# A change to a kernel

A Trainium2 kernel in raw Bass. Each change is traced through the code before it is run; then its result is given, and at the end why.

## The inputs

The reference program's inputs, by name, type and shape:

~~~text
x: float32 [4, 512, 512]
ctx_1024: float32 [4, 512, 256]
L0_attn_w_atten: float32 [1536, 512]
L0_attn_w_proj: float32 [512, 512]
L0_xattn_Wq: float32 [128, 256]
L0_xattn_bq: float32 [128]
L0_xattn_Wk: float32 [128, 256]
L0_xattn_bk: float32 [128]
L0_ffn_W_router: float32 [512, 8]
L0_ffn_We_gate: float32 [8, 512, 352]
L0_ffn_We_up: float32 [8, 512, 352]
L0_ffn_We_down: float32 [8, 352, 512]
L0_ffn_Ws_gate: float32 [512, 704]
L0_ffn_Ws_up: float32 [512, 704]
L0_ffn_Ws_down: float32 [704, 512]
~~~

## The kernel

This version passes the check below. Parts that the changes do not touch are left out, as marked.

~~~python
from contextlib import ExitStack
import numpy as np
import concourse.bass as bass
from concourse import mybir
P = 128
F32 = mybir.dt.float32
F32R = mybir.dt.float32r
I32 = mybir.dt.int32
ALU = mybir.AluOpType
ACT = mybir.ActivationFunctionType
AX_X = mybir.AxisListType.X
BATCHES, TOKENS, DIM = 4, 512, 512
CTX = 256
HEADS, HDIM = 16, 32
EXPERTS, EDIM = 8, 352
# ... lines 16 to 18 left out
TILES = BATCHES * TT
CC = DIM // P
GROUPS = HEADS * HDIM // P
GH = P // HDIM
STEPS = GROUPS * TT
# ... lines 24 to 27 left out
SLOT_COLS = ROUTED_TILES + 2
GU_SIZE, D_SIZE = SLOTS * 2 * DIM * EDIM, SLOTS * EDIM * DIM
EXP_LAG, INVERT_LAG, TURN_LAG, WEIGH_LAG = 1, 2, 3, 4
HCHUNKS = [(f * P, min(P, EDIM - f * P)) for f in range((EDIM + P - 1) // P)]
NF = len(HCHUNKS)
EPS = 1e-5
SCALE = float(HDIM) ** -0.5
MASKED = -1e30
LOWEST = -3e38
PLACES = STEPS * GH
FFN_PLACE = BATCHES * PLACES + 4
QUERIES, KEYS = (-1, -1, 1, 1), (3, 5, 7, 7)
# ... lines 40 to 46 stand in the diff
SAME_VALUE_COPIES = (13, 16, 24, 26)
# ... lines 48 to 61 stand in the diff
    energy=(12, 13, 15, 16), energy_max=(12, 13, 15, 16), energy_exp=(14, 15, 16, 21), energy_divide=(15, 18, 21, 25),
    attention_turn=(32, 34, 34, 35), attention_copy=(33, 34, 35, 35),
    second_stats=(23, 31, 31, 32), second_variance=(33,), second_scale=(36, 37, 40, 41), second_turn=(40, 41, 42, 43),
# ... lines 65 to 71 stand in the diff
    project=((16, 16, 17, 17), (18, 18, 19, 19), (20, 20, 21, 21), (22, 22, 23, 23)), add_projected=(18, 20, 22, 24),
    second_stats=(19, 21, 23, 25), second_variance=(26,), attention_turn=(25, 26, 27, 27), attention_copy=(25, 26, 27, 28),
# ... lines 74 to 80 stand in the diff
            return stack.enter_context(nc.sbuf_tensor(name, shape, dt))
        def sem(name):
            return stack.enter_context(nc.semaphore(name))
        def under(name, shape, dt=F32):
            with ExitStack() as at:
                return at.enter_context(nc.sbuf_tensor(name, shape, dt))
        with ExitStack() as low:
            xnT_low = low.enter_context(nc.sbuf_tensor("xnT_low", [P, CC, TOKENS], F32R))
            wqk_high = [low.enter_context(nc.sbuf_tensor(f"wqk_high{g}", [P, CC, 2 * P], F32R)) for g in range(GROUPS)]
        acc = sb("acc", [P, TILES, DIM])
        ident = sb("ident", [P, P])
# ... lines 92 to 100 left out
        def sb(name, shape, dt=F32):
            return attention.enter_context(nc.sbuf_tensor(name, shape, dt))
# ... lines 103 to 108 left out
        assert (2 + CC + 4) * TOKENS >= 2 * CC * EDIM + NF * DIM
# ... lines 110 to 140 left out
        bias_sb = sb("bias_sb", [P, 2])
        iota8 = sb("iota8", [P, TT, EXPERTS])
        power = sb("power", [P, TT])
        class Norm:
            def __init__(self, name):
                self.stats = sb(name + "_stats", [P, TT, 6])
# ... lines 147 to 160 left out
        silu_unused = sb("silu_unused", [P, 1])
# ... lines 162 to 171 left out
        RES = (BATCHES - 1) * TT
        def weight_pieces():
            values = [tuple(w[:, c:c + 2, :] for w in (wv_sb, wv_high, wv_low)) for c in (0, 2)]
# ... lines 175 to 187 left out
        def sb(name, shape, dt=F32):
            return stack.enter_context(nc.sbuf_tensor(name, shape, dt))
        gu_raw = sb("gu_raw", [P, 2 * CC, EDIM])
        d_raw = sb("d_raw", [P, NF, DIM])
        gu_hi, d_hi, gu_lo, d_lo = [], [], [], []
        def weight_slot(k):
            gu_hi.append(sb(f"gu_hi{k}", [P, 2 * CC, EDIM], F32R))
            d_hi.append(sb(f"d_hi{k}", [P, NF, DIM], F32R))
            gu_lo.append(sb(f"gu_lo{k}", [P, 2 * CC, EDIM], F32R))
            d_lo.append(sb(f"d_lo{k}", [P, NF, DIM], F32R))
        weight_slot(0)
        class Path:
            def __init__(self, name, xT_bank, buffers):
# ... lines 201 to 211 left out
                self.h_done = sem(name + "_h_done")
                self.hT_mm = sem(name + "_hT_mm")
# ... lines 214 to 216 left out
                self.y_out = sem(name + "_y_out")
        G_BANK, U_BANK, HT_BANK, Y_BANK, COUNT_BANK = 0, 1, 5, 3, 7
        shared = Path("shared", None, 2)
        sg = sb("sg", [P, EDIM])
        hidden = sb("hidden", [P, NF * P])
        h_hi = sb("h_hi", [P, NF, P], F32R)
        h_lo = sb("h_lo", [P, NF, P], F32R)
# ... lines 224 to 236 left out
        both = sb("both", [P, TILES, EXPERTS])
        tots = sb("tots", [P, TILES, EXPERTS])
        before = sb("before", [P, TILES + 1, EXPERTS])
# ... lines 240 to 252 left out
        ps = stack.enter_context(nc.psum_tensor("ps", [P, 8, 512], F32))
        S_BANK, T_BANK, O_BANK, QK_BANK, X_BANK = 0, 2, 4, 5, 6
        HALVES = (slice(0, TOKENS // 2), slice(TOKENS // 2, TOKENS))
# ... lines 256 to 265 left out
        def unit(G, i, half=0):
# ... lines 267 to 272 left out
        def first_bank(b, t):
            if b == 0:
                return X_BANK + t % 2
            return X_BANK if t % 2 == (b == 1) else QK_BANK
        def first_norm_places(b):
# ... lines 278 to 288 stand in the diff
        TABLE_PLACES = (36, 36, 37, 37, 38, 38, 39, 39)
        LAG, STORE_LAG = 2, 5
        def shared_step(place):
            return divmod(place - 1, 3)
        INVERSE_COLS = [slice(TOKENS - P, TOKENS)] * (TT - 1) + [slice(TOKENS - 2 * P, TOKENS - P)]
# ... lines 294 to 300 left out
        def group_start(G):
            b, g = divmod(G, GROUPS)
            return b * PLACES + (g - 1) * STEPS if g else (b - 1) * PLACES
        def units_at(place, early_at, first_at, at):
            return [(G, i) for G in range(1, ALL_GROUPS)
                    for i, when in enumerate(early_at[G] if G in early_at else at if G % GROUPS else first_at)
                    if group_start(G) + when == place]
        def chunks_at(place, start, at):
            return [c for c in range(CC) if max(0, start + at[c]) == place]
        def tiles_at(place, start, at):
            return [t for t, when in enumerate(at) if start + when == place]
        def cross_at(place):
            for p in range(BATCHES):
                since = place - (p + 1) * PLACES
# ... lines 315 to 392 left out
        cur_copied = sem("cur_copied")
        x_arrived = sem("x_arrived")
        y_stored = sem("y_stored")
        y_all = sem("y_all")
        y_cleared = sem("y_cleared")
# ... lines 398 to 403 stand in the diff
        W_LOADS = 5
        STACK = 2 * 3 * 16
        ROUTER_LINKS = 20
        def weight_chunks(gu, d):
            return ([gu[:, i:i + 2, :] for i in range(0, 2 * CC, 2)] +
                    [d[:, 0:NF - 1, :], d[0:HCHUNKS[-1][1], NF - 1, :]])
# ... lines 410 to 416 left out
        out_v = out.rearrange("(t p) d -> p t d", p=P)
# ... lines 418 to 424 left out
        def _(sp):
            def stack_high(G, i, half=0, cols=slice(0, TOKENS), done=stacked):
                sp.wait_ge(rope_high, unit(G, i, half) + 1)
                for j in ((0, 1), (0, 2))[i]:
                    sp.dma_start(stacks[G % 2][i][j * HDIM:(j + 1) * HDIM, :, cols].bitcast(F32),
                                 rope_b[i][:, cols]).then_inc(done, 16)
            def stack_low(G, i, half=0, cols=slice(0, TOKENS), done=stacked):
                j = (2, 1)[i]
                sp.wait_ge(rope_done, unit(G, i, half) + 1)
                sp.dma_start(stacks[G % 2][i][j * HDIM:(j + 1) * HDIM, :, cols].bitcast(F32),
                             rope_a[i][:, cols]).then_inc(done, 16)
# ... lines 436 to 444 left out
            def load_residual(p):
# ... lines 446 to 448 left out
                sp.dma_start(acc[:, RES:RES + TT, :], x_v[p]).then_inc(residual_loaded, 16)
# ... lines 450 to 453 left out
            def store_mixed(p):
                sp.wait_ge(xm_added, p * TT + TT)
                sp.dma_start(mixed_v[:, p * TT:(p + 1) * TT, :], acc[:, RES:RES + TT, :]).then_inc(mixed_stored, 16)
# ... lines 457 to 465 left out
            def load_weights(s):
                if not isinstance(s, int) or s:
                    sp.wait_ge(lo_made, s * WC)
                f0, fn = HCHUNKS[-1]
                sp.dma_start(gu_raw[:], gu_v[:, bass.ds(s * (2 * CC), 2 * CC), :]).then_inc(raw_loaded, 16)
                sp.dma_start(d_raw[:, 0:NF - 1, :], d_v[bass.ds(s * EDIM, (NF - 1) * P), :]
                             .rearrange("(f p) n -> p f n", p=P)).then_inc(raw_loaded, 16)
                sp.dma_start(d_raw[0:fn, NF - 1, :], d_v[bass.ds(s * EDIM + f0, fn), :]).then_inc(raw_loaded, 16)
# ... lines 474 to 489 left out
            for half, done in enumerate((stacked_first, stacked)):
                stack_high(0, 0, half, HALVES[half], done)
                stack_low(0, 0, half, HALVES[half], done)
# ... lines 493 to 499 left out
            RAW_X, RESIDUAL, LOAD_ACC = 8, 3, (BATCHES - 1) * PLACES + 48
            LAST_PROJECTION = (BATCHES - 1) * PLACES + 62
            FIRST_TOKENS = (BATCHES - 1) * PLACES + 56
            WEIGHTS_PLACE = group_start(ALL_GROUPS - 1) + ROPE_SUM[1]
            for place in range(FFN_PLACE):
                for G, i in units_at(place, OWN_SUM, FIRST_ROPE_SUM, ROPE_SUM):
                    stack_high(G, i)
                    stack_low(G, i)
                if place == group_start(1) + OWN_SUM[1][1]:
                    load_x(1)
                if place == group_start(2) + OWN_SUM[2][1]:
                    for dst, src in ((wq_sb[:], wqT.rearrange("(c p) n -> p c n", p=P)),
                                     (wk_sb[:], wkT.rearrange("(c p) n -> p c n", p=P)),
                                     (wr_sb[:], wr.rearrange("(c p) n -> p c n", p=P)),
                                     (bias_sb[:, 0:1], bq), (bias_sb[:, 1:2], bk)):
                        sp.dma_start(dst, src).then_inc(w_loaded, 16)
                    load_context(0)
                b, at = divmod(place, PLACES)
                if at == CROSS["energy"][-1] + 1 and 0 < b < BATCHES:
                    load_context(b)
                if at == RAW_X and 0 < b < BATCHES - 1:
                    load_x(b + 1)
                if at == RESIDUAL and 0 < b < BATCHES:
# ... lines 523 to 526 left out
                if place == LOAD_ACC:
# ... lines 528 to 530 left out
                    sp.dma_start(acc[:, 0:2 * TT, :], mixed_v[:, 0:2 * TT, :]).then_inc(acc_loaded, 16)
# ... lines 532 to 538 left out
                for p, since, when in cross_at(place):
                    if since in when["store_mixed"]:
                        store_mixed(p)
                    if since in when["store"]:
                        store_xn3(p)
                    if since in when["store_turned"]:
# ... lines 545 to 547 left out
            sp.dma_start(acc[:, 2 * TT:RES, :], mixed_v[:, 2 * TT:RES, :]).then_inc(acc_loaded, 16)
# ... lines 549 to 560 left out
            def store_tiles(e):
                lo, hi = block_range(sp, e)
                with sp.Fori(lo, hi) as j:
                    sp.wait_ge(routed.y_out, j + 2)
# ... lines 565 to 577 left out
            sp.wait_ge(y_stored, total * 16 + 16)
            sp.nop().then_inc(y_all, 1)
            for j in range(TILES + 3, 2 * TILES + STORE_LAG):
                if j < 2 * TILES:
                    load_tokens(j)
# ... lines 583 to 592 stand in the diff
            nc.gpsimd.memset(ident[:], 0.0).then_inc(zeroed, 1)
            nc.gpsimd.memset(power[:], -0.5).then_inc(zeroed, 1)
            pool.wait_ge(zeroed, 3)
            nc.gpsimd.affine_select(out=ident[:], in_=ident[:], compare_op=ALU.not_equal, fill=1.0, base=0,
                                    pattern=[[-1, P]], channel_multiplier=1).then_inc(consts, 1)
# ... lines 598 to 610 left out
            def times_sine(G, i, half=0, cols=slice(0, TOKENS)):
                low = rope_a[i][:, cols]
                pool.wait_ge(rope_raw, 2 * unit(G, i, half) + 1)
                nc.gpsimd.tensor_tensor(low, low, sin_sb[:, cols], ALU.mult).then_inc(rope_sine, 1)
            def low_of_sum(G, i, half=0, cols=slice(0, TOKENS)):
                low, high = rope_a[i][:, cols], rope_b[i][:, cols]
                pool.wait_ge(rope_high, unit(G, i, half) + 1)
                nc.gpsimd.tensor_tensor(low.bitcast(F32R), low, high, ALU.subtract).then_inc(rope_done, 1)
# ... lines 619 to 627 left out
            for half in range(2):
                times_sine(0, 0, half, HALVES[half])
                times_sine(0, 1, half, HALVES[half])
                low_of_sum(0, 0, half, HALVES[half])
                low_of_sum(0, 1, half, HALVES[half])
            for place in range(FFN_PLACE):
                for G, i in units_at(place, OWN_RAW, FIRST_ROPE_RAW, ROPE_RAW):
                    times_sine(G, i)
                for G, i in units_at(place, OWN_SUM, FIRST_ROPE_SUM, ROPE_SUM):
                    low_of_sum(G, i)
                if place // PLACES < BATCHES - 1 and place % PLACES in (LN1 if place // PLACES else FIRST_LN1)["variance"]:
                    root(norm1, place // PLACES + 1)
# ... lines 640 to 696 left out
        def _(act):
            def copy_turned(norm, k, t, dst, bank):
                act.wait_ge(norm.turned, k * TT + t + 1)
                nc.scalar.copy(dst, ps[:, bank, :].rearrange("p (c n) -> p c n", c=CC)).then_inc(norm.copied, 1)
# ... lines 701 to 704 left out
            def weight_high(k):
                raw, high, low = pieces[k]
                nc.scalar.copy(high, raw).then_inc(w_high, 1)
            def exponentials(n, h):
# ... lines 709 to 712 left out
                nc.scalar.activation(pr, pr, ACT.Exp, bias=nb[:, n % 2, h:h + 1], scale=SCALE,
                                     accum_out=sums[:, n % 2, h:h + 1]).then_inc(exp_done, 1)
            def copy_probsT(n, h):
# ... lines 716 to 719 left out
                nc.scalar.copy(probsT[n % 2][:, h, 0:w], ps[:, T_BANK + h % 2, 0:w]).then_inc(pT_done, 1)
            def copy_inverse(n):
# ... lines 722 to 725 left out
                nc.scalar.copy(inverseT[:, G % 2, i * P:(i + 1) * P], ps[:, T_BANK, INVERSE_COLS[i]])\
                    .then_inc(inverse_done, 1)
            def copy_values(b, t, bank):
# ... lines 729 to 731 left out
                nc.scalar.copy(value_tile(b, t), ps[:, bank, :].rearrange("p (g n) -> p g n", g=GROUPS)).then_inc(v_done, 1)
            def cross(place):
                for p, since, when in cross_at(place):
                    for i in tiles_at(since, 0, when["context_copy"]):
                        act.wait_ge(qk2_mm, 2 * p + 2)
                        nc.scalar.activation(ctx_sb[:, i, :], ps[:, X_BANK + 1 - i, :], ACT.Identity,
                                             bias=bias_sb[:, i:i + 1], scale=1.0).then_inc(qk2_done, 1)
                    for t in tiles_at(since, 0, when["energy_exp"]):
# ... lines 740 to 745 left out
                        nc.scalar.activation(xn[:, t, :], ps[:, X_BANK + t % 2, :], ACT.Exp, bias=a_nb[:, t:t + 1],
                                             scale=1.0, accum_out=a_sums[:, t:t + 1]).then_inc(e_exp, 1)
                    for t in tiles_at(since, 0, when["attention_copy"]):
                        act.wait_ge(aT_mm, p * TT + t + 1)
                        act.wait_ge(proj_mm, p * TT + TT)
                        nc.scalar.copy(attT[:, :, t * P:(t + 1) * P],
# ... lines 752 to 757 left out
                        copy_turned(norm2, p, t, xn_xT[:, t, :, :], second_bank(p, t))
                    for t in tiles_at(since, 0, when["third_copy"]):
                        copy_turned(norm3, p, t, xn_xT[:, t, :, :], X_BANK + t % 2)
                    if since in when["router_copy"]:
                        act.wait_ge(r_mm, p + 1)
# ... lines 763 to 769 stand in the diff
                src, dst = weight_chunks(gu_raw, d_raw)[i], weight_chunks(gu_hi[buf], d_hi[buf])[i]
                nc.scalar.copy(dst, src).then_inc(hi_made, 1)
            def attend(place):
                h = place % GH
                n = step_at(place, EXP_LAG)
                if n is not None:
# ... lines 776 to 784 left out
                for b in range(BATCHES):
                    for t in tiles_at(place, b * PLACES, value_places(b)[1]):
                        copy_values(b, t, QK_BANK if b else FIRST_VALUE_BANKS[t])
                for b in range(1, BATCHES):
                    for t in tiles_at(place, (b - 1) * PLACES, first_norm_places(b)["copy"]):
                        copy_first_turned(b, t)
                for k, at in enumerate(SPLIT_WEIGHTS):
                    if place == at:
                        weight_high(k)
                cross(place)
                if place in SPLIT_PLACES:
                    if place == SPLIT_PLACES[0]:
                        act.wait_ge(raw_loaded, RAW)
                        act.wait_ge(s_mm, (ALL_STEPS - TT) * GH)
                    high_part(0, 0, SPLIT_PLACES.index(place))
            def split(n, buf, parts):
                for i in parts:
                    high_part(n, buf, i)
            def turn(path, j):
# ... lines 804 to 810 left out
                nc.scalar.copy(path.xT_hi[buf][:], source.rearrange("p (c n) -> p c n", c=CC)).then_inc(path.xT_hi_done, 1)
            def silu(path, j):
                act.wait_ge(path.gu_mm, j + 1)
                nc.scalar.activation(sg[:], ps[:, G_BANK, 0:EDIM], ACT.Silu).then_inc(path.sg_done, 1)
            def hidden_high(path, j):
                act.wait_ge(path.hT_mm, j + 1)
                nc.scalar.copy(h_hi[:], ps[:, HT_BANK, 0:NF * P].rearrange("p (f n) -> p f n", f=NF))\
                    .then_inc(path.h_hi_done, 1)
            def put_routed(j):
                act.wait_ge(routed.y_mm, j + 1)
                act.wait_ge(y_stored, j * 16 + 16)
                nc.scalar.copy(y_sb[:], ps[:, Y_BANK, :]).then_inc(routed.y_out, 1)
            def stack_first_keys(half, done):
                cols = HALVES[half]
                act.wait_ge(rope_high, unit(0, 1, half) + 1)
                for j in (0, 2):
                    act.dma_start(stacks[0][1][j * HDIM:(j + 1) * HDIM, :, cols].bitcast(F32), rope_b[1][:, cols])\
                        .then_inc(done, 16)
                act.wait_ge(rope_done, unit(0, 1, half) + 1)
                act.dma_start(stacks[0][1][HDIM:2 * HDIM, :, cols].bitcast(F32), rope_a[1][:, cols]).then_inc(done, 16)
            for t in range(TT):
                copy_first_turned(0, t)
            for half, done in enumerate((stacked_first, stacked)):
                stack_first_keys(half, done)
            for place in range(FFN_PLACE):
                attend(place)
            turn(shared, 0)
            for place in range(SHARED_PLACES):
                for half in range(2):
                    attend(FFN_PLACE + 2 * place + half)
# ... lines 841 to 854 stand in the diff
                    high_part(1, 1, place - NEXT_SPLIT)
            hidden_high(shared, TILES - 1)
            act.wait_ge(slots_ready, 2)
            for e in range(EXPERTS):
                lo, hi = block_range(act, e)
# ... lines 860 to 868 stand in the diff
                if e == 0:
                    act.wait_ge(shared.y_mm, TILES)
                split(e + 2, e % 2, range(CC, WC))
                with act.Fori(lo + 1, hi) as j:
                    silu(routed, j)
                    turn(routed, j + 1)
                    put_routed(j - 1)
                    hidden_high(routed, j)
            for j in range(TILES, 2 * TILES):
                if j + 1 < 2 * TILES:
                    turn(shared, j + 1)
                silu(shared, j)
# ... lines 881 to 887 stand in the diff
            for _ in range(WARM):
                nc.tensor.matmul(ps[:, S_BANK, 0:P], mask[:, 0:P], mask[:, 0:P], start=True, stop=True)
            pe.wait_ge(consts, 3)
            def turn_tile(norm, k, t, bank):
                pe.wait_ge(norm.scaled, k * TT + t + 1)
                for c in range(CC):
                    part = xn_xT[:, t, c, :] if norm is norm1 else xn[:, t, c * P:(c + 1) * P]
                    last = nc.tensor.transpose(ps[:, bank, c * P:(c + 1) * P], part, ident[:])
                last.then_inc(norm.turned, 1)
# ... lines 897 to 922 left out
            def project_qk(G, i, chunks, bank, cols=slice(0, TOKENS)):
# ... lines 924 to 940 left out
                at = slice(i * P, (i + 1) * P)
                high, low = wqk_high[g], wqk_low[g]
                products = ((high, xnT_high), (high, xnT_low), (low, xnT_high)) if b else ((wqk[g], xnT),)
                for c in chunks:
                    for k, (w, xT) in enumerate(products):
                        last = nc.tensor.matmul(ps[:, bank, cols], w[:, c, at], xT[:, c, cols],
                                                start=(c == 0 and k == 0), stop=(c == CC - 1 and k == len(products) - 1))
                if CC - 1 in chunks:
                    last.then_inc(qk_mm, 1)
            def values(b, t, chunks, bank=QK_BANK):
# ... lines 951 to 966 left out
                for c in chunks:
                    for k, (xT, w) in enumerate(products):
# ... lines 969 to 984 left out
            def turn_probs(n, h):
# ... lines 986 to 992 left out
                for j in range(n % TT + 1):
                    last = nc.tensor.transpose(ps[:, T_BANK + h % 2, j * P:(j + 1) * P],
                                               probs[n % TT][:, h, j * P:(j + 1) * P], ident[:])
                last.then_inc(pT_mm, 1)
            def turn_inverse(n, turned):
# ... lines 998 to 1000 left out
                nc.tensor.transpose(ps[:, T_BANK, INVERSE_COLS[n % TT]], inverse[:, n % 2, :], ident[:])\
                    .then_inc(inverse_mm, 1)
            def weigh(n):
# ... lines 1004 to 1010 left out
                for j in range(i + 1):
                    v = value_tile(b, j)
                    for h in range(GH):
                        last = nc.tensor.matmul(ps[h * HDIM:(h + 1) * HDIM, O_BANK, i * P:(i + 1) * P],
# ... lines 1015 to 1017 left out
                last.then_inc(pv_mm, 1)
# ... lines 1019 to 1033 left out
            def project_context(p, i):
# ... lines 1035 to 1044 left out
                for c in range(NCTX):
                    last = nc.tensor.matmul(ps[:, X_BANK + 1 - i, :], w[:, c, :], ctx_sb[:, c, :],
                                            start=(c == 0), stop=(c == NCTX - 1))
                last.then_inc(qk2_mm, 1)
# ... lines 1049 to 1055 left out
            def turn_attention(p, t):
# ... lines 1057 to 1061 left out
                for c in range(TT):
                    last = nc.tensor.transpose(ps[:, X_BANK + t % 2, c * P:(c + 1) * P],
                                               xn[:, t, c * P:(c + 1) * P], ident[:])
                last.then_inc(aT_mm, 1)
            def mix(p, t, chunks):
# ... lines 1067 to 1076 left out
                for c in chunks:
                    last = nc.tensor.matmul(ps[:, X_BANK + t % 2, :], xn_xT[:, t, c, :], attT[:, c, :],
                                            start=(c == 0), stop=(c == TT - 1))
                if TT - 1 in chunks:
                    last.then_inc(xm_mm, 1)
            def router(p):
                pe.wait_ge(norm3.copied, p * TT + TT)
                for c in range(CC):
                    last = nc.tensor.matmul(ps[c * HDIM:(c + 1) * HDIM, X_BANK, :], wr_sb[:, c, :], xn_xT[:, :, c, :],
                                            start=True, stop=True, skip_group_check=True)
                last.then_inc(r_mm, 1)
            def turn_router(p):
                pe.wait_ge(r_copied, p + 1)
                for t in range(TT):
                    last = nc.tensor.transpose(ps[:, X_BANK, t * P:(t + 1) * P], logits_sb(p)[:, t * P:(t + 1) * P], ident[:])
                last.then_inc(r_turned, 1)
# ... lines 1093 to 1115 left out
            def attend(place):
# ... lines 1117 to 1139 left out
                for b in range(1, BATCHES):
                    for t in tiles_at(place, (b - 1) * PLACES, first_norm_places(b)["turn"]):
                        turn_first(b, t)
                cross(place)
            def turn(path, j):
                pe.wait_ge(path.x_loaded, j + 1)
                for c in range(CC):
                    last = nc.tensor.transpose(ps[:, path.xT_bank, c * P:(c + 1) * P], path.x[:, c * P:(c + 1) * P], ident[:])
                last.then_inc(path.x_turned, 1)
            def gate_up(path, j, buf, chunks=range(CC)):
# ... lines 1150 to 1152 left out
                high, low = path.xT_hi[k], path.xT_lo[k]
                for c in chunks:
                    for i, (xT, w) in enumerate(((high, gu_hi[buf]), (high, gu_lo[buf]), (low, gu_hi[buf]))):
                        for m, bank in enumerate((G_BANK, U_BANK)):
                            last = nc.tensor.matmul(ps[:, bank, 0:EDIM], xT[:, c, :], w[:, m * CC + c, :],
                                                    start=(c == 0 and i == 0), stop=(c == CC - 1 and i == 2))
                if chunks[-1] == CC - 1:
                    last.then_inc(path.gu_mm, 1)
            def down(path, j, buf):
                pe.wait_ge(path.hT_done, j + 1)
                for f, (f0, fn) in enumerate(HCHUNKS):
                    for i, (h, w) in enumerate(((h_hi, d_hi[buf]), (h_hi, d_lo[buf]), (h_lo, d_hi[buf]))):
                        last = nc.tensor.matmul(ps[:, Y_BANK, :], h[0:fn, f, :], w[0:fn, f, :],
                                                start=(f == 0 and i == 0), stop=(f == NF - 1 and i == 2))
                last.then_inc(path.y_mm, 1)
            def turn_hidden(path, j):
                pe.wait_ge(path.h_done, j + 1)
                for f in range(NF):
                    last = nc.tensor.transpose(ps[:, HT_BANK, f * P:(f + 1) * P], hidden[:, f * P:(f + 1) * P], ident[:])
                last.then_inc(path.hT_mm, 1)
            for half in range(2):
# ... lines 1174 to 1178 left out
                for i in range(2):
                    pe.wait_ge(wqk_loaded[i], 16)
                    project_qk(0, i, range(CC), FIRST_QK_BANKS[half][i], HALVES[half])
# ... lines 1182 to 1186 left out
            for place in range(SHARED_PLACES):
# ... lines 1188 to 1196 left out
                for part in tiles_at(place, 0, TABLE_PLACES):
                    pe.wait_ge(columns_made, 1 + part * LANE_PART // TILES)
                    pe.wait_ge(lanes_made, part + 1)
                    for i in range(part * LANE_PART, (part + 1) * LANE_PART):
                        last = nc.tensor.matmul(ps[:, COUNT_BANK, 2 * P:2 * P + SLOT_COLS], in_lane[:, i, :],
                                                in_column[:, i, :], start=(i == 0), stop=(i == 2 * TILES - 1))
                    if part == len(TABLE_PLACES) - 1:
                        last.then_inc(table_mm, 1)
# ... lines 1205 to 1210 left out
                if j >= 0 and step == 1:
                    gate_up(shared, j, 0, range(CC // 2, CC))
                    if j == TILES - 1:
                        turn(routed, 0)
                if j >= 0 and step == 2:
                    if j:
                        pe.wait_ge(shared.y_out, j)
                        down(shared, j - 1, 0)
                    turn_hidden(shared, j)
            pe.wait_ge(slots_ready, 2)
            for e in range(EXPERTS):
# ... lines 1222 to 1226 left out
                turn(routed, lo + 1)
                if e == 0:
                    pe.wait_ge(shared.y_out, TILES)
                    down(shared, TILES - 1, 0)
                else:
                    pe.wait_ge(routed.y_out, lo)
                    down(routed, lo - 1, e % 2)
                turn_hidden(routed, lo)
                if e == 0:
                    pe.wait_ge(shared.y_out, TILES + 1)
                with pe.Fori(lo + 1, hi) as j:
                    gate_up(routed, j, (e + 1) % 2)
                    turn(routed, j + 1)
                    pe.wait_ge(routed.y_out, j)
                    down(routed, j - 1, (e + 1) % 2)
                    turn_hidden(routed, j)
            pe.wait_ge(lo_made, SLOTS * WC)
            for j in range(TILES, 2 * TILES):
                gate_up(shared, j, 1)
                if j == TILES:
                    total = pe.value_load(first_i[0:1, EXPERTS:EXPERTS + 1], min_val=EXPERTS * LEAST, max_val=ROUTED_TILES)
                    pe.wait_ge(routed.y_out, total)
                    down(routed, total - 1, 0)
                else:
                    if j == TILES + 1:
                        pe.wait_ge(routed.y_out, total + 1)
                    pe.wait_ge(shared.y_out, j)
# ... lines 1254 to 1260 stand in the diff
            def tile_stats(norm, b, t):
                source = raw_x(t) if norm is norm1 else acc[:, RES + t, :]
                nc.vector.bn_stats(norm.stats[:, t, :], source).then_inc(norm.stats_made, 1)
            def variances(norm, k):
                per = 2 * TT
                dve.wait_ge(norm.stats_made, k * per + TT)
                pass_wait(dve)
                for t in range(TT):
                    nc.vector.bn_aggr(norm.mv[:, t, :], norm.stats[:, t, :]).then_inc(norm.stats_made, 1)
                dve.wait_ge(norm.stats_made, k * per + per)
                nc.vector.tensor_scalar(norm.veps[:], norm.mv[:, :, 1], EPS, None, ALU.add).then_inc(norm.var_made, 1)
            def scale(norm, k, b, t):
                if t == 0:
                    dve.wait_ge(norm.root_made, k + 1 + (norm is norm1 and k > 0))
                source, dst = (raw_x(t), raw_x(t)) if norm is norm1 else (acc[:, RES + t, :], xn[:, t, :])
                nc.vector.tensor_scalar(dst, source, norm.mv[:, t, 0:1], norm.rstd[:, t:t + 1],
                                        ALU.subtract, ALU.mult).then_inc(norm.scaled, 1)
            pieces = weight_pieces()
            def weight_low(k):
                raw, high, low = pieces[k]
# ... lines 1281 to 1285 left out
                nc.vector.tensor_tensor(low, raw, high.bitcast(F32), ALU.subtract).then_inc(w_split, 1)
            swap = [i ^ GH for i in range(32)]
            def rope_products(G, i, bank, half=0, cols=slice(0, TOKENS)):
                raw, low, high = ps[:, bank, cols], rope_a[i][:, cols], rope_b[i][:, cols]
# ... lines 1290 to 1294 left out
                nc.vector.stream_shuffle(low, raw, swap).then_inc(rope_raw, 1)
                nc.vector.tensor_tensor(high, raw, cos_sb[:, cols], ALU.mult).then_inc(rope_raw, 1)
            def rope_add(G, i, half=0, cols=slice(0, TOKENS)):
                low, high = rope_a[i][:, cols], rope_b[i][:, cols]
                dve.wait_ge(rope_sine, unit(G, i, half) + 1)
                dve.wait_ge(rope_raw, 2 * unit(G, i, half) + 2)
                nc.vector.tensor_tensor(low, low, high, ALU.add).then_inc(rope_sum, 1)
                dve.wait_ge(rope_sum, unit(G, i, half) + 1)
                nc.vector.tensor_copy(high.bitcast(F32R), low).then_inc(rope_high, 1)
            def mask_and_max(n, h):
# ... lines 1305 to 1309 left out
                nc.vector.tensor_tensor_reduce(probs[n % TT][:, h, 0:w], ps[:, S_BANK + h % 2, 0:w],
                                               mask[:, TOKENS - w:], 1.0, LOWEST, ALU.add, ALU.max,
# ... lines 1312 to 1335 left out
            def add_to_residual(p, t, ready, added):
# ... lines 1337 to 1339 left out
                at = acc[:, RES + t, :]
                nc.vector.tensor_tensor(at, at, ps[:, X_BANK + t % 2, :], ALU.add)\
                    .then_inc(added, 1)
            def first_norm(place):
                b = place // PLACES + 1
                if b < BATCHES:
                    start = (b - 1) * PLACES
                    for t in tiles_at(place, start, first_norm_places(b)["stats"]):
# ... lines 1348 to 1351 left out
                    if place - start in first_norm_places(b)["variance"]:
                        variances(norm1, b)
                    for t in tiles_at(place, start, first_norm_places(b)["scale"]):
                        scale(norm1, b, b, t)
                    for t in tiles_at(place, start, first_norm_places(b)["low"]):
                        dve.wait_ge(norm1.copied, b * TT + t + 1)
                        cols = slice(t * P, (t + 1) * P)
                        nc.vector.tensor_tensor(xnT_low[:, :, cols], ps[:, first_bank(b, t), :].rearrange("p (c n) -> p c n", c=CC),
                                                xnT_high[:, :, cols].bitcast(F32), ALU.subtract).then_inc(xnT_low_done, 1)
# ... lines 1361 to 1370 left out
            def route(b, part):
# ... lines 1372 to 1379 left out
                if part == 0:
# ... lines 1381 to 1383 left out
                    nc.vector.tensor_tensor(r_t[:], r_lg[:], wide(r_m[:]), ALU.subtract).then_inc(r_shift, 1)
# ... lines 1385 to 1437 left out
            def low_part(n, buf, i):
                dve.wait_ge(hi_made, n * WC + (i + 1))
                src, high, dst = (weight_chunks(gu, d)[i] for gu, d in
                                  ((gu_raw, d_raw), (gu_hi[buf], d_hi[buf]), (gu_lo[buf], d_lo[buf])))
                nc.vector.tensor_tensor(dst, src, high.bitcast(F32), ALU.subtract).then_inc(lo_made, 1)
            def first_stats(half):
# ... lines 1444 to 1450 left out
                for t in tiles:
                    nc.vector.bn_aggr(norm1.mv[:, t, :], norm1.stats[:, t, :]).then_inc(norm1.stats_made, 1)
                dve.wait_ge(norm1.stats_made, 4 * half + 4)
                at = slice(2 * half, 2 * half + 2)
                nc.vector.tensor_scalar(norm1.veps[:, at], norm1.mv[:, at, 1], EPS, None, ALU.add).then_inc(norm1.var_made, 1)
# ... lines 1456 to 1475 left out
            for path in (shared, routed):
                dve.nop().then_inc(path.y_out, 1)
# ... lines 1478 to 1484 left out
            def add_choices():
                dve.wait_ge(xn3_stored, 16 * BATCHES)
                nc.vector.tensor_tensor(both[:], onehot[:, 0], onehot[:, 1], ALU.add).then_inc(both_done, 1)
# ... lines 1488 to 1531 left out
            def mark_lanes(part):
                at = slice(part * LANE_PART, (part + 1) * LANE_PART)
                nc.vector.tensor_tensor(in_lane[:, at, :], lane_f[:, at].unsqueeze(2).to_broadcast([P, LANE_PART, P]),
                                        lanes[:].unsqueeze(1).to_broadcast([P, LANE_PART, P]),
                                        ALU.is_equal).then_inc(lanes_made, 1)
            def turn(path, j):
# ... lines 1538 to 1540 left out
                nc.vector.tensor_tensor(path.xT_lo[buf][:], source.rearrange("p (c n) -> p c n", c=CC),
                                        path.xT_hi[buf][:].bitcast(F32), ALU.subtract).then_inc(path.xT_done, 1)
            def gate_by_up(path, j):
                dve.wait_ge(path.sg_done, j + 1)
                nc.vector.tensor_tensor(hidden[:, 0:EDIM], sg[:], ps[:, U_BANK, 0:EDIM], ALU.mult).then_inc(path.h_done, 1)
            def hidden_low(path, j):
                dve.wait_ge(path.h_hi_done, j + 1)
                nc.vector.tensor_tensor(h_lo[:], ps[:, HT_BANK, 0:NF * P].rearrange("p (f n) -> p f n", f=NF),
                                        h_hi[:].bitcast(F32), ALU.subtract).then_inc(path.hT_done, 1)
            def add_shared(j):
                dve.wait_ge(shared.y_mm, j + 1)
                if j == 0:
                    dve.wait_ge(acc_loaded, 32)
                if j >= TILES:
                    dve.wait_ge(shared.y_out, j - TILES + 2)
                nc.vector.tensor_tensor(acc[:, j % TILES, :], acc[:, j % TILES, :], ps[:, Y_BANK, :], ALU.add)\
                    .then_inc(shared.y_out, 1)
            def add_picked(t):
                dve.wait_ge(pick_loaded[t % 2], (t // 2) * 32 + 32)
                if t < TILES - 1:
                    dve.wait_ge(shared.y_out, TILES + t + 2)
                else:
                    dve.wait_ge(shared.y_out, t + 2)
                for k in range(2):
                    nc.vector.scalar_tensor_tensor(
                        out=acc[:, t, :], in0=picked[:, t % 2, k, :], scalar=weight[:, k, t:t + 1], in1=acc[:, t, :],
                        op0=ALU.mult, op1=ALU.add).then_inc(acc_link, 1)
# ... lines 1568 to 1570 left out
            for t in range(2):
                scale(norm1, 0, 0, t)
            first_stats(1)
            dve.wait_ge(tables_loaded, 32)
            rope_products(0, 0, FIRST_QK_BANKS[0][0], 0, HALVES[0])
            dve.wait_ge(norm1.root_made, 2)
            for t in range(2, TT):
                scale(norm1, 0, 0, t)
            rope_products(0, 1, FIRST_QK_BANKS[0][1], 0, HALVES[0])
            for i in range(2):
                rope_add(0, i, 0, HALVES[0])
            for i in range(2):
                rope_products(0, i, FIRST_QK_BANKS[1][i], 1, HALVES[1])
            for i in range(2):
                rope_add(0, i, 1, HALVES[1])
# ... lines 1586 to 1588 left out
            nc.vector.memset(hidden[:, EDIM:NF * P], 0.0).then_inc(padded, 1)
            dve.wait_ge(padded, 1)
            turn(shared, 0)
            for place in range(SHARED_PLACES):
# ... lines 1593 to 1595 left out
                if j >= 0 and step == 1:
                    turn(shared, j + 1)
                if j >= 0 and step == 2:
                    gate_by_up(shared, j)
                    if j == TILES - 1:
                        turn(routed, 0)
                if j >= 1 and step == 0:
                    if j >= 2:
                        add_shared(j - 2)
                    hidden_low(shared, j - 1)
# ... lines 1606 to 1619 left out
                for part, at in enumerate(LANE_PLACES):
                    if place == at:
# ... lines 1622 to 1624 left out
                    nc.vector.tensor_copy(table[:], ps[:, COUNT_BANK, 2 * P:2 * P + SLOT_COLS]).then_inc(table_made, 1)
                if place - NEXT_SPLIT in range(WC):
                    low_part(1, 1, place - NEXT_SPLIT)
            add_shared(TILES - 2)
            hidden_low(shared, TILES - 1)
            for e in range(EXPERTS):
# ... lines 1631 to 1640 stand in the diff
                for i in range(CC, WC):
                    low_part(e + 2, e % 2, i)
                with dve.Fori(lo + 1, hi) as j:
                    gate_by_up(routed, j)
                    turn(routed, j + 1)
                    hidden_low(routed, j)
            for j in range(TILES, 2 * TILES):
                if j + 1 < 2 * TILES:
                    turn(shared, j + 1)
# ... lines 1650 to 1656 stand in the diff
                        add_picked(t - LAG)
                    elif t == TILES // 2:
                        add_picked(t - LAG)
                        add_picked(t - 1)
# ... lines 1661 to 1667 stand in the diff
    by_feature = np.repeat(np.arange(HDIM // 2), 2)
    sign = np.tile(np.array([-1.0, 1.0], np.float32), HDIM // 2)
    cos = np.cos(angle)[:, by_feature].T
    sin = (np.sin(angle)[:, by_feature] * sign).T
    return (np.ascontiguousarray(np.repeat(cos, GH, axis=0), np.float32),
# ... lines 1673 to 1676 left out
def kernel(**inputs):
# ... lines 1678 to 1682 left out
    gate, up = (np.split(i[n], SHARED, axis=1) for n in ("L0_ffn_Ws_gate", "L0_ffn_Ws_up"))
    first_gu, second_gu = (np.stack([g, u])[None] for g, u in zip(gate, up))
    first_d, second_d = (d[None] for d in np.split(i["L0_ffn_Ws_down"], SHARED, axis=0))
# ... lines 1686 to 1703 left out
~~~

## The check

Each version is built for the chip and then run in the instruction-level simulator with its race detector on. The run must end, and the outputs must be finite and agree with the reference within bounds. A version can fail by a data race, a semaphore race, a deadlock, NaN or inf, wrong values, a read of memory that it has not written, or a refusal by the build. The simulator fills memory that was never written with NaN and refuses most reads of bytes that still belong to an earlier tile.

## Change 1, to the kernel above

~~~diff
--- before.py
+++ after.py
@@ -40,7 +40,7 @@
 ROPE_RAW, ROPE_SUM = (1, 7), (4, 9)
 FIRST_QUERIES, FIRST_KEYS = (45, 45, 46, 47), (50, 51, 51, 52)
 FIRST_ROPE_RAW, FIRST_ROPE_SUM = (47, 53), (49, 55)
-SPLIT_WEIGHTS = (28, 46, 52, 57, 70, 78)
+SPLIT_WEIGHTS = (18, 46, 52, 57, 70, 78)
 VALUES = ((-5, -5, -3, -3), (9, 9, 10, 10), (11, 12, 12, 14), (24, 24, 25, 26))
 VALUE_COPIES = (-3, 10, 14, 26)
 SAME_VALUES = ((9, 9, 10, 11), (14, 15, 15, 16), (24, 24, 24, 24), (25, 25, 26, 26))
@@ -48,14 +48,14 @@
 OWN_QUERIES = {1: (1, 1, 1, 4), 2: (-2, -2, -1, 0), 3: (-11, -9, -6, -2), 4: (46, 47, 47, 48),
                10: (1, 1, 2, 2), 15: (-1, -1, 1, 1)}
 OWN_KEYS = {1: (3, 7, 7, 7), 2: (0, 2, 3, 3), 3: (-1, 1, 3, 3), 4: (48, 49, 51, 51), 10: (4, 5, 7, 7), 15: (3, 3, 4, 5)}
-OWN_RAW = {1: (5, 8), 2: (0, 5), 3: (0, 7), 4: (49, 55), 10: (2, 7), 15: (1, 5)}
-OWN_SUM = {1: (7, 10), 2: (3, 8), 3: (3, 9), 4: (51, 57), 10: (5, 9), 15: (3, 7)}
+OWN_RAW = {1: (5, 8), 2: (0, 5), 3: (0, 7), 4: (49, 55), 10: (2, 7), 15: (1, 6)}
+OWN_SUM = {1: (7, 10), 2: (3, 8), 3: (3, 9), 4: (51, 57), 10: (5, 9), 15: (3, 8)}
 FIRST_VALUES = ((-1, -1, -1, -1), (5, 7, 7, 9), (9, 10, 10, 10), (10, 10, 12, 13))
 FIRST_VALUE_COPIES = (-1, 10, 11, 14)
-LN1 = dict(stats=(13, 15, 17, 19), variance=(22,), scale=(25, 27, 28, 29), turn=(39, 40, 41, 42), copy=(39, 40, 41, 42),
-           low=(40, 41, 42, 43))
-FIRST_LN1 = dict(LN1, stats=(22, 25, 27, 29), variance=(31,), scale=(33, 34, 35, 36), turn=(40, 41, 42, 43), copy=(40, 41, 42, 43),
-                 low=(41, 42, 43, 44))
+LN1 = dict(stats=(13, 15, 17, 19), variance=(22,), scale=(25, 27, 28, 29), turn=(39, 40, 42, 43), copy=(39, 40, 42, 43),
+           low=(40, 41, 43, 44))
+FIRST_LN1 = dict(LN1, stats=(22, 25, 27, 29), variance=(31,), scale=(34, 36, 37, 38), turn=(40, 41, 43, 44), copy=(40, 41, 43, 44),
+                 low=(41, 42, 44, 45))
 CROSS = dict(
     project=((17, 18, 19, 19), (23, 24, 25, 26), (22, 23, 25, 30), (30, 31, 31, 32)), add_projected=(20, 26, 31, 32),
     context=(2, 8), context_copy=(7, 9),
@@ -65,7 +65,7 @@
     second_copy=(40, 41, 42, 43),
     mix=((44, 44, 45, 45), (46, 46, 49, 49), (47, 47, 53, 55), (55, 55, 57, 57)), add_mixed=(46, 49, 55, 57),
     third_stats=(47, 51, 55, 58), third_variance=(59,), third_scale=(60, 60, 60, 63), third_turn=(61, 61, 62, 65),
-    third_copy=(61, 62, 63, 64), store_mixed=(59,), store=(63,), store_turned=(67,), router=(67,), router_copy=(68,), router_turn=(69,), route=(70, 72, 87))
+    third_copy=(61, 62, 63, 64), store_mixed=(59,), store=(63,), store_turned=(67,), router=(67,), router_copy=(68,), router_turn=(69,), route=(70, 72, 87), route_exp=(70,))
 LAST_CROSS = dict(
     CROSS, context=(2, 7), context_copy=(7, 9), energy=(10, 11, 14, 15), energy_max=(10, 11, 14, 15),
     energy_exp=(12, 14, 15, 16), energy_divide=(14, 18, 19, 20),
@@ -74,7 +74,7 @@
     second_scale=(28, 28, 29, 29), second_turn=(30, 30, 31, 31), second_copy=(30, 31, 31, 32),
     mix=((33, 33, 34, 34), (35, 35, 36, 36), (37, 37, 38, 38), (39, 39, 40, 40)), add_mixed=(35, 37, 39, 41),
     third_stats=(36, 38, 40, 42), third_variance=(43,), third_scale=(45, 45, 46, 46), third_turn=(47, 47, 48, 48),
-    third_copy=(47, 48, 48, 49), store_mixed=(), router=(50,), router_copy=(50,), router_turn=(52,), route=(52, 53, 54))
+    third_copy=(47, 48, 48, 49), store_mixed=(), router=(50,), router_copy=(51,), router_turn=(52,), route=(53, 55, 56), route_exp=(54,))
 def build(nc, x, ctxT, waT, wpT, wqT, wkT, bq, bk, wr, we, cosT, sinT, out):
     with ExitStack() as stack:
         def sb(name, shape, dt=F32):
@@ -278,11 +278,13 @@
             return LN1 if b > 1 else FIRST_LN1
         def second_bank(p, t):
             return X_BANK + (t % 2 if p == BATCHES - 1 else 1)
-        SPLIT_PLACES = tuple((BATCHES - 1) * PLACES + at for at in (54, 56, 58, 60, 62, 64))
+        SPLIT_PLACES = tuple((BATCHES - 1) * PLACES + at for at in (51, 52, 53, 55, 65, 67))
         CONSTS, LANE_PART = 7, 4
         WARM = 13
         SHARED_PLACES = 1 + 3 * TILES
         NEXT_SPLIT = 15
+        SILU_PLACES = (1, 25)
+        SOONER = 3
         BOTH_PLACE, COUNT_PLACE, SUM_PLACE, EXPERT_PLACE, ROW_PLACE, SLOT_PLACE = 27, 28, 29, 30, 31, 32
         COLUMN_PLACES = (33, 34)
         LANE_PLACES = (33, 34, 35, 35, 36, 36, 37, 37)
@@ -398,6 +400,10 @@
         pick_loaded = [sem("pick_loaded0"), sem("pick_loaded1")]
         acc_link = sem("acc_link")
         stored = sem("stored")
+        last_high = sem("last_high")
+        last_low = sem("last_low")
+        last_y = sem("last_y")
+        last_out = sem("last_out")
         waited = sem("waited")
         def pass_wait(eng):
             eng.nop().then_inc(waited, 1)
@@ -583,10 +589,12 @@
                 t = j - TILES - STORE_LAG
                 if t >= 0:
                     sp.wait_ge(acc_link, 2 * (t + 1))
-                    if t == TILES - 1:
-                        sp.wait_ge(shared.y_out, 2 * TILES + 1)
-                    sp.dma_start(out_v[:, t, :], acc[:, t, :]).then_inc(stored, 16)
-            sp.wait_ge(stored, 16 * TILES)
+                    if t < TILES - 1:
+                        sp.dma_start(out_v[:, t, :], acc[:, t, :]).then_inc(stored, 16)
+            for half, cols in enumerate(HALVES):
+                sp.wait_ge(last_out, half + 1)
+                sp.dma_start(out_v[:, TILES - 1, cols], acc[:, TILES - 1, cols]).then_inc(stored, 16)
+            sp.wait_ge(stored, 16 * (TILES + 1))
         @block.gpsimd
         def _(pool):
             nc.gpsimd.memset(mask[:], 0.0).then_inc(zeroed, 1)
@@ -763,7 +771,7 @@
                         if p < BATCHES - 1:
                             act.wait_ge(xn3_stored, 16 * (p + 1))
                         nc.scalar.copy(logits_sb(p), ps[:, X_BANK, :]).then_inc(r_copied, 1)
-                    if since == when["route"][0]:
+                    if since in when["route_exp"]:
                         act.wait_ge(r_shift, p + 1)
                         nc.scalar.activation(r_sc[:], r_t[:], ACT.Exp).then_inc(r_exp, 1)
             def high_part(n, buf, i):
@@ -841,14 +849,14 @@
                 j, step = shared_step(place)
                 if j >= 0 and step == 1:
                     turn(shared, j + 1)
-                    if j == 0:
-                        nc.scalar.activation(silu_unused[:], bias_sb[:, 0:1], ACT.Silu)
                 if j >= 0 and step == 2:
                     silu(shared, j)
                     if j == TILES - 1:
                         turn(routed, 0)
                 if j >= 1 and step == 0:
                     hidden_high(shared, j - 1)
+                if place in SILU_PLACES:
+                    nc.scalar.activation(silu_unused[:], bias_sb[:, 0:1], ACT.Silu)
                 if place - NEXT_SPLIT in range(WC):
                     if place == NEXT_SPLIT:
                         act.wait_ge(raw_loaded, 2 * RAW)
@@ -860,9 +868,10 @@
                 if e == 0:
                     lo = 0
                 act.wait_ge(raw_loaded, (e + 3) * RAW)
-                split(e + 2, e % 2, range(CC))
+                split(e + 2, e % 2, range(SOONER))
                 silu(routed, lo)
                 turn(routed, lo + 1)
+                split(e + 2, e % 2, range(SOONER, CC))
                 if e:
                     put_routed(lo - 1)
                 hidden_high(routed, lo)
@@ -881,7 +890,11 @@
                 if j == TILES:
                     total = act.value_load(first_i[0:1, EXPERTS:EXPERTS + 1], min_val=EXPERTS * LEAST, max_val=ROUTED_TILES)
                     put_routed(total - 1)
-                hidden_high(shared, j)
+                if j < 2 * TILES - 1:
+                    hidden_high(shared, j)
+            act.wait_ge(shared.hT_mm, 2 * TILES)
+            for f in range(NF):
+                nc.scalar.copy(h_hi[:, f, :], ps[:, HT_BANK, f * P:(f + 1) * P]).then_inc(last_high, 1)
         @block.tensor
         def _(pe):
             pe.wait_ge(zeroed, 1)
@@ -1254,7 +1267,14 @@
                     down(shared, j - 1, 1)
                 turn_hidden(shared, j)
             pe.wait_ge(shared.y_out, 2 * TILES)
-            down(shared, 2 * TILES - 1, 1)
+            for half, cols in enumerate(HALVES):
+                for f, (f0, fn) in enumerate(HCHUNKS):
+                    if half == 0:
+                        pe.wait_ge(last_low, f + 1)
+                    for i, (h, w) in enumerate(((h_hi, d_hi[1]), (h_hi, d_lo[1]), (h_lo, d_hi[1]))):
+                        last = nc.tensor.matmul(ps[:, Y_BANK, cols], h[0:fn, f, :], w[0:fn, f, cols],
+                                                start=(f == 0 and i == 0), stop=(f == NF - 1 and i == 2))
+                last.then_inc(last_y, 1)
         @block.vector
         def _(dve):
             dve.wait_ge(consts, 3)
@@ -1631,10 +1651,12 @@
                 lo, hi = block_range(dve, e)
                 if e == 0:
                     lo = 0
-                for i in range(CC):
+                for i in range(SOONER):
                     low_part(e + 2, e % 2, i)
                 gate_by_up(routed, lo)
                 turn(routed, lo + 1)
+                for i in range(SOONER, CC):
+                    low_part(e + 2, e % 2, i)
                 if e == 0:
                     add_shared(TILES - 1)
                 hidden_low(routed, lo)
@@ -1650,7 +1672,13 @@
                 gate_by_up(shared, j)
                 if j > TILES:
                     add_shared(j - 1)
-                hidden_low(shared, j)
+                if j < 2 * TILES - 1:
+                    hidden_low(shared, j)
+                else:
+                    for f in range(NF):
+                        dve.wait_ge(last_high, f + 1)
+                        nc.vector.tensor_tensor(h_lo[:, f, :], ps[:, HT_BANK, f * P:(f + 1) * P], h_hi[:, f, :].bitcast(F32),
+                                                ALU.subtract).then_inc(last_low, 1)
                 t = j - TILES
                 if t >= LAG:
                     if t < TILES // 2:
@@ -1661,7 +1689,10 @@
                     else:
                         add_picked(t - 1)
             add_picked(TILES - 1)
-            add_shared(2 * TILES - 1)
+            for half, cols in enumerate(HALVES):
+                dve.wait_ge(last_y, half + 1)
+                at = acc[:, TILES - 1, cols]
+                nc.vector.tensor_tensor(at, at, ps[:, Y_BANK, cols], ALU.add).then_inc(last_out, 1)
 def rope_tables():
     theta = (1.0 / np.float32(10000.0) ** (np.arange(0, HDIM, 2, dtype=np.float32) / np.float32(HDIM))).astype(np.float32)
     angle = np.outer(np.arange(TOKENS, dtype=np.float32), theta).astype(np.float32)
~~~

### Trace

1. The diff in order.
 - `SPLIT_WEIGHTS[0]` goes 28→18 (`w_high`, `wqk_high[0]`).
 - `OWN_RAW[15]`/`OWN_SUM[15]` move by one place.
 - `LN1`, `FIRST_LN1` scale/turn/copy/low move by up to two places (banks 5, 6).
 - `route_exp` is split from `route`, and `LAST_CROSS` router_copy/route move (bank 6, `r_copied`, `r_shift`, `r_exp`).
 - `SPLIT_PLACES` becomes 51..67.
 - Constants `SILU_PLACES`, `SOONER` and semaphores `last_high`, `last_low`, `last_y`, `last_out` are new.
 - SP stores the last tile in two halves.
 - ACT issues the unused Silu twice, cuts the routed split at 3, and copies the last `h_hi` by f.
 - PE runs the last `down` as two column halves of `Y_BANK`.
 - DVE cuts `low_part` at 3, makes the last `h_lo` by f from `HT_BANK`, and adds the last tile in halves.

2. Weights at place 18. `weight_high(0)` copies raw into high and increments `w_high`; call order is unchanged. The waits in `weight_low` are left out, so nothing printed shows an overlap.

3. Group 15. Its key projection chunks are at (3, 3, 4, 5). Raw products move to 6 and the sum to 8, so the producer still precedes its consumer. On SP, ROPE_SUM-based places and `stack_high(G, i)` use the same `OWN_SUM`, so all engines see one table.

4. Norm places. For b=2, t=2 turns in bank 6 at 42, copies at 42 and is read by DVE `low` at 43. For t=3 the bank is 5, with turn 43 and low 44. `FIRST_QUERIES` start in bank 5 at 45, and `mix` starts in bank 6 at 44. Does the delay reverse an order? No: each low is placed before the next use. For b=1, t=3 sits in bank 6 with turn 44 and low 45; cross work of batch 0 starts only at place 64, and group 4's queries start at 46. FIRST scales end at 38, before turn 41..44. The exact PE waits are left out.

5. Routing. The last batch has router 50, copy 51, turn 52, part 0 at 53, exponential at 54, part 1 at 55, last part at 56. ACT waits `act.wait_ge(r_shift, p + 1)`, supplied by part 0 at 53. Route ends at 256+56=312; `BOTH_PLACE` 27 corresponds to 260+54=314. The order holds. Other batches take exp at 70, where `route[0]` was, so there is one increment per batch.

6. Split of slot 0. PLACES is 64, so the places are 243, 244, 245, 247, 257, 259, all below FFN_PLACE=260. Six indices match the six chunks. Weight loads are issued at 224+9=233, before 243. ACT's `s_mm` threshold is (64-4)*4=240, scores of the steps before rel 48, which is before rel 51. No circular need shows in the printed lines.

7. Unused Silu. Place 1 gives j=0, step 0; place 25 gives j=8, step 0. It reads `bias_sb` and writes `silu_unused`, both existing names; nobody is shown reading the result.

8. Routed split. With e=0: ACT makes chunks 0, 1, 2 of slot 2, `silu(routed, 0)`, `turn(routed, 1)`, chunk 3, later 4 and 5. DVE takes 0, 1, 2, then `gate_by_up`, turn, chunk 3. `hi_made` thresholds n*6+i+1 rise in the same order. Could ACT overwrite `gu_hi[e%2]` still being read? The previous tile's silu waited for `gu_mm`, after its gate_up. The d chunks 4 and 5 keep their place. For e=7 the same holds with slot 9. Gate_up of `lo` needs slot e+1, already counted. No cycle appears.

9. Final hidden tile. PE's `turn_hidden(shared, 2*TILES-1)` makes `hT_mm` 2*TILES, and ACT waits for exactly that. It follows `down(2*TILES-2)`, so h_hi is free, matmuls completing in order. ACT then copies f=0, 1, 2 with `last_high` 1, 2, 3; DVE waits f+1 and increments `last_low`; PE waits f+1 in half 0 only, and after half 0 all three are met. The last chunk uses 96 partitions. Values and counts are right.

10. Does the chunking keep banks apart? After `last_high`=1, DVE reads `ps[:, HT_BANK, 0:128]` while ACT, with no wait on `last_low`, proceeds to read `ps[:, HT_BANK, 128:256]`. That is bank 5, the same partitions, two engines. The Trainium skill's PSUM page counts even two reads by different engines in one bank and quadrant as a collision, disjoint columns included. The old code waited for the whole copy before DVE read. This is a concrete suspicion, since f=1's copy is ready as f=0 ends.

11. Final `down`. PE waits y_out 2*TILES: one nop plus 2*TILES-1 adds, so Y_BANK is free. Half 0 runs nine matmuls into columns 0:256 and increments `last_y` to 1. Half 1 then begins `start=True` into 256:512 of the same `Y_BANK`. The only PE wait in the loop is `if half == 0: pe.wait_ge(last_low, f + 1)`. DVE, after `dve.wait_ge(last_y, half + 1)` with 1, reads `ps[:, Y_BANK, cols]`, columns 0:256. Nothing orders that read against half 1's nine matmuls. The clearing of written-bits does not alter half 0's data, so values survive arithmetically, but a TensorE write and a VectorE read share bank 3 in all four quadrants. This follows to a bank conflict.

12. Last add and stores. `add_picked(TILES-1)` precedes both half adds on DVE; the `last_y` wait stands between but does not itself cover acc. The printed chain inside `add_picked` likewise has no wait between its two updates; this neighbour stays a secondary risk. SP waits `acc_link` 2*TILES, then `last_out` 1 and 2. Stores number TILES-1+2, and `stored` is awaited at 16*(TILES+1). DMA of half 0 and the DVE write of half 1 touch disjoint bytes.

13. Weighing. Schedule moves, counts and the semaphores close. Two unguarded same-bank overlaps remain: ACT and DVE reading HT_BANK, met first, and PE writing Y_BANK beside the DVE read. If the detector compares only byte ranges, the columns are disjoint and the version could pass. On the stated rule of banks, a PSUM bank conflict is the expected first failure.

Verdict before the run: it fails with a data race (chance of passing: 46 in 100).

### Result

The version failed with a data race.

~~~text
PsumBankConflict: PSUM bank conflict (core 0): DVE READ(ps) and the earlier Activation READ(ps) both use PSUM bank 5, partitions 0-31, and nothing orders them: the earlier instruction is Activation instruction #1009 and engine DVE is only synchronized with Activation instructions through #1007.
Prior Instruction I-3048 : ACT TensorCopy out=[dt.float32r@h_hi_set+256:[[384, 128], [1, 128]]] in=[dt.float32@ps_set+2816:[[4096, 128], [1, 128]]]  update:S[last_high]++1
Current Instruction I-12976 : DVE TensorTensor wait:S[last_high]>=1 out=[dt.float32r@h_lo_set:[[384, 128], [1, 128]]] in=[dt.float32@ps_set+2560:[[4096, 128], [1, 128]], dt.float32@h_hi_set:[[384, 128], [1, 128]]] op=AluOpType.subtract  update:S[last_low]++1
~~~

## Trying a fix

Step 10 found it: DVE's f=0 subtract (input 2560, bank 5) is synchronized through Activation #1007, while #1009 reads column 256 (2816), the f=2 copy. DVE must wait for `last_high` NF. Step 11's `Y_BANK` overlap gets another bank; step 12's `acc` read, a wait.

~~~diff
--- before.py
+++ after.py
@@ -1273,5 +1273,5 @@
                         pe.wait_ge(last_low, f + 1)
                     for i, (h, w) in enumerate(((h_hi, d_hi[1]), (h_hi, d_lo[1]), (h_lo, d_hi[1]))):
-                        last = nc.tensor.matmul(ps[:, Y_BANK, cols], h[0:fn, f, :], w[0:fn, f, cols],
+                        last = nc.tensor.matmul(ps[:, (Y_BANK, U_BANK)[half], cols], h[0:fn, f, :], w[0:fn, f, cols],
                                                 start=(f == 0 and i == 0), stop=(f == NF - 1 and i == 2))
                 last.then_inc(last_y, 1)
@@ -1676,6 +1676,6 @@
                     hidden_low(shared, j)
                 else:
+                    dve.wait_ge(last_high, NF)
                     for f in range(NF):
-                        dve.wait_ge(last_high, f + 1)
                         nc.vector.tensor_tensor(h_lo[:, f, :], ps[:, HT_BANK, f * P:(f + 1) * P], h_hi[:, f, :].bitcast(F32),
                                                 ALU.subtract).then_inc(last_low, 1)
@@ -1690,8 +1690,9 @@
                         add_picked(t - 1)
             add_picked(TILES - 1)
+            dve.wait_ge(acc_link, 2 * TILES)
             for half, cols in enumerate(HALVES):
                 dve.wait_ge(last_y, half + 1)
                 at = acc[:, TILES - 1, cols]
-                nc.vector.tensor_tensor(at, at, ps[:, Y_BANK, cols], ALU.add).then_inc(last_out, 1)
+                nc.vector.tensor_tensor(at, at, ps[:, (Y_BANK, U_BANK)[half], cols], ALU.add).then_inc(last_out, 1)
 def rope_tables():
     theta = (1.0 / np.float32(10000.0) ** (np.arange(0, HDIM, 2, dtype=np.float32) / np.float32(HDIM))).astype(np.float32)
~~~

All three ACT copies now precede the DVE reads of bank 5. Half 1 goes to `U_BANK`, whose last reader, `gate_by_up`, raised the `h_done` that PE awaited in `turn_hidden`; DVE then reads bank 3 while PE writes bank 1. `acc_link` reaches 2 * TILES from earlier DVE updates, so its wait can end. The waits form no cycle. The remaining risk is another ordering fault in the tail, which the first conflict hid. Chance of passing: 88 in 100.

The patched version passed the check.

The run confirms that the three hunks together pass; no hunk was tested alone, and the version was not run on a chip. Both bank overlaps are cured. The `NF` wait gives up overlapping ACT's later copies with DVE's first subtract. The need for the added `acc_link` wait is not proven. The cause's "DVE must wait for `last_high` NF" holds only while the chunks share `HT_BANK`; separate banks would also do.

## Why change 1 failed

The rule, from the message and the Trainium skill's PSUM page, goes by bank and quadrant, two reads by different engines included; disjoint columns do not help. Before the change, `hidden_low` waited on `h_hi_done`, raised by one copy of all chunks, and the last `down` raised `y_mm` only after its last matmul into `Y_BANK`.

A chip would be harmed where the reads overlap: the skill measured the ScalarE-read with VectorE-read pair raising `PSUM_COLLISION`, mostly with wrong data. This kernel on a chip: not run.

The trace in hindsight. Step 10 decided it. It took chunk 1 as the partner; the message names chunk 2, and nothing orders either.

Step 3 is wrong that SP's ROPE_SUM-based places use `OWN_SUM`: `WEIGHTS_PLACE` reads `ROPE_SUM[1]`, which the change leaves at 9; the `units_at` calls and the place of `load_x(1)` read `OWN_SUM`. Its order for group 15 still holds.

Step 4 is false in "before turn 41..44": `FIRST_LN1` has `turn=(40, 41, 43, 44)`. The scales at 34, 36, 37, 38 still precede it.

The first result settles step 13's doubt: the detector goes by bank, not byte ranges. Step 11's overlap in `Y_BANK` was not reported by it; the patched version removes that overlap, and no run shows it by itself.

Steps 2 and 4 rested partly on left-out waits. Step 12's doubt about the two updates inside `add_picked` is settled: the version before the change and the patched version both have them unchanged, and both passed; the patched version adds a wait only after them.

To carry over. When one PSUM read or write is cut into chunks so that two engines can pipeline, check that chunks in flight together lie in different banks (or quadrants), because disjoint columns of one bank still collide, reads included.
